# A change to a kernel

A Trainium2 kernel in raw Bass. Each change is traced through the code before it is run; then its result is given, and at the end why.

## The inputs

From the reference program:

~~~python
kernel_name = 'mk_flamingo_gated_d2_seqx_r8_6ae345'
~~~

The reference program's inputs, by name, type and shape:

~~~text
x: float32 [16, 128, 256]
fside_S2_0: float32 [128]
ctx_2048: float32 [16, 128, 256]
mask_BxS2_bk0: bool [16, 128]
g_xattn: float32 [2]
g_ffn: float32 [2]
L0_xattn_k: float32 [16, 256]
L0_ffn_gate_w: float32 [32, 256]
L0_ffn_gate_b: float32 [32]
L0_ffn_w_gate: float32 [32, 256, 128]
L0_ffn_b_gate: float32 [32, 128]
L0_ffn_w_up: float32 [32, 256, 128]
L0_ffn_b_up: float32 [32, 128]
L0_ffn_w_down: float32 [32, 128, 256]
L0_ffn_b_down: float32 [32, 256]
L1_ffn_gate_weight: float32 [32, 256]
L1_ffn_gate_up_proj: float32 [32, 192, 256]
L1_ffn_down_proj: float32 [32, 256, 96]
~~~

## The kernel

This version passes the check below. Parts that the changes do not touch are left out, as marked.

~~~python
import concourse.bass as bass
from concourse import mybir
from contextlib import ExitStack
def kernel_body(
    nc: bass.Bass,
    x_rows: bass.AP,
    ctx_rows: bass.AP,
    ctx_cols: bass.AP,
    ctx_batch: bass.AP,
    filt: bass.AP,
    skip_cols: bass.AP,
    mask: bass.AP,
    gates: bass.AP,
    router0: bass.AP,
    router0_bias: bass.AP,
    in_bias0: bass.AP,
    down_bias0: bass.AP,
    experts0: bass.AP,
    router1: bass.AP,
    experts1: bass.AP,
    out: bass.AP,
# ... lines 22 to 28 stand in the diff
    ACT = mybir.ActivationFunctionType
    AX = mybir.AxisListType
    PE, DVE, ACTIVATION = mybir.EngineType.PE, mybir.EngineType.DVE, mybir.EngineType.Activation
    ds = bass.ds
    P = 128
    NT = x_rows.shape[1]
    D = x_rows.shape[2]
    KB = D // P
    NB = ctx_batch.shape[0]
    G = P // NB
    TOK = NT * P
    NE = experts0.shape[1]
    CH = 512
    NCH = TOK // CH
    TPC = CH // P
    BG = CH // P
    NG = NB // BG
    BODY = 4
    WR = D + NE
    WT = P + 2
    SMAX = 2 * P
    LAST = 6
    EPS = 1e-5
    LIMIT = 7.0
    ALPHA = 1.702
    NEG = 1e30
# ... lines 55 to 60 stand in the diff
        def sb(name, shape, dt=fp32):
            return ctx.enter_context(nc.sbuf_tensor(name, shape, dt))
        def sem(name):
# ... lines 64 to 66 left out
        X = sb("X", [P, NT * D])
        cols = sb("cols", [P, KB, NT, P])
        scratch = sb("scratch", [P, 4096])
# ... lines 70 to 74 left out
        prod = sb("prod", [P, KB, 1024])
# ... lines 76 to 80 left out
        stats = sb("stats", [P, NT, 6])
# ... lines 82 to 89 left out
        ones = sb("ones", [P, P])
        up = sb("up", [P, 1 + P])
        eye2 = sb("eye2", [2 * NE, NE])
        no_row = sb("no_row", [P, D])
# ... lines 94 to 98 left out
        iota_f = sb("iota_f", [P, P])
        gate_in = sb("gate_in", [P, 4])
        tg = sb("tg", [P, 4])
# ... lines 102 to 104 left out
        rt = [sb(f"rt{m}", [P, KB * NE]) for m in range(2)]
        rt_bias = sb("rt_bias", [P, NE])
        in_b = sb("in_b", [2 * NE, 2 * P])
# ... lines 108 to 116 stand in the diff
        n_e = sb("n_e", [P, NE])
        act_k = sb("act_k", [P, NT, 8])
        n_tiles = sb("n_tiles", [P, NE])
# ... lines 120 to 122 left out
        tab = sb("tab", [P, 4])
# ... lines 124 to 133 left out
        idx_y = sb("idx_y", [P, 2, 2], i32)
# ... lines 135 to 138 left out
        kv = scratch[:, :].rearrange("p (s k n) -> p s k n", s=2, k=KB)
# ... lines 140 to 144 left out
        xT_all = scratch[:, :].rearrange("p (k n) -> p k n", k=KB)
        lgT = prod[0:NE, :, :].rearrange("p k n -> p (k n)")
        lg = toep[:, :, :].rearrange("p s (t e) -> p (s t) e", e=NE)
# ... lines 148 to 154 stand in the diff
        acc1 = scratch[:, :]
        work = fold1[:, :, :].rearrange("p k n -> p (k n)")
        gmin = work[:, 0:512].rearrange("p (s t n) -> p s t n", s=2, t=2)
        umin = work[:, 512:1024].rearrange("p (s t n) -> p s t n", s=2, t=2)
        at = 4 * WR
        xt = X[:, 0:at].rearrange("p (s t n) -> p s t n", s=2, t=2)
        xT = X[:, at:at + 4 * D].rearrange("p (s n) -> p s n", s=2)
        y = X[:, at + 4 * D:at + 8 * D].rearrange("p (s t n) -> p s t n", s=2, t=2)
# ... lines 163 to 176 left out
        lg2 = lg[:, :, :].rearrange("p t e -> p (t e)")
        bank = [ctx.enter_context(nc.psum_tensor(f"bank{i}", [P, 512], fp32)) for i in range(8)]
# ... lines 179 to 186 left out
        s_const = sem("s_const")
# ... lines 188 to 193 left out
        s_sd = sem("s_sd")
        s_sums = [sem(f"s_sums{c}") for c in range(NCH)]
        s_chain = sem("s_chain")
# ... lines 197 to 208 stand in the diff
                return
            eng.wait_ge(s, n)
        def by_two(eng, step, n, peel):
            for t in range(peel):
                step(t, t % 2)
            with eng.Fori(peel // 2, n // 2, 1) as pair:
                for p in range(2):
                    step(2 * pair + p, p)
        def by_tiles(eng, m, step, lag):
            eng.wait_ge(N[m]["tab"], 1)
            more = eng.value_load(cnt_i[0:1, 0:1], min_val=0, max_val=TOK * TOPK[m] // P)
            bodies = (more + (BODY - 1)) // BODY + NE // BODY
            for v in range(8):
                step(v, v % 2, 0)
            with eng.Fori(4, bodies, 1) as q:
                for p in range(2):
                    step(2 * q + p, p, 0)
            for n in range(lag):
                step(2 * bodies + n, n % 2, n + 1)
            return bodies
        def due(v, over, lag):
            return not (isinstance(v, int) and v < lag) and over <= lag
        def experts_of(engine, v, pairs=1):
            _, values = nc.values_load_multi_w_load_instructions(
# ... lines 233 to 245 left out
        def _(sp):
            def load_experts(m, src, quarters=(0, 1, 2, 3)):
                n, width = NE // 4, src.shape[2]
                for e in [q * n for q in quarters]:
                    if m == 0 and e == NE - n:
                        sp.wait_ge(A["tp"], NT)
                    sp.dma_start(wts[:, e * width:(e + n) * width],
                                 src[:, e:e + n, :].rearrange("p e n -> p (e n)")).then_inc(s_w[m], 16)
            def experts(m):
                s = M[m]
                for c in range(NCH):
                    sp.wait_ge(N[m]["xn"], TPC * (c + 1))
# ... lines 258 to 271 stand in the diff
                for r in range(2):
                    sp.wait_ge(s[f"sc{r}"], bodies * 32)
                n = TPC * D
# ... lines 275 to 281 stand in the diff
                         bass.AP(tensor=filt.tensor, offset=1, ap=[[1, P], [P + D, NT], [1, D]])).then_inc(s_toep, 16)
            sp.dma_start(skc[:, :], skip_cols).then_inc(s_par, 16)
            sp.dma_start(gate_in[:, :], gates.partition_broadcast(P)).then_inc(s_par, 16)
            sp.dma_start(cols[:, :, :, :], ctx_cols).then_inc(s_cols, 16)
            sp.dma_start(rows[:, :], ctx_rows.rearrange("p t d -> p (t d)")).then_inc(s_ctx, 16)
            sp.dma_start(mask_u8[:, :], mask).then_inc(s_par2, 16)
            sp.dma_start(rt[0][:, :], router0).then_inc(s_par2, 16)
            sp.dma_start(rt[1][:, :], router1).then_inc(s_par2, 16)
            sp.dma_start(rt_bias[:, :], router0_bias.partition_broadcast(P)).then_inc(s_par2, 16)
# ... lines 291 to 302 stand in the diff
            for g in range(3, NG):
                load_memory(g)
            load_experts(1, experts1, (2, 3))
            experts(1)
            for c in range(NCH):
                sp.wait_ge(M[1]["x"], c + 1)
                n = TPC * D
                sp.dma_start(out.rearrange("p t d -> p (t d)")[:, c * n:(c + 1) * n], X[:, c * n:(c + 1) * n])\
                    .then_inc(s_out, 16)
            sp.wait_ge(s_out, 16 * NCH)
        @block.gpsimd
        def _(pool):
# ... lines 315 to 320 left out
            g.memset(ones[:, :], 1.0).then_inc(s_const, 1)
            g.memset(cum[:, :, :], 0.0).then_inc(s_const, 1)
            g.memset(no_row[:, :], 0.0).then_inc(s_const, 1)
            g.iota(steps_i[:, :], pattern=[[P, NT - 1]], base=P, channel_multiplier=0).then_inc(s_const, 1)
            g.iota(tile_i[:, :], pattern=[[P, 2]], base=0, channel_multiplier=1).then_inc(s_const, 1)
            g.iota(iota_i[:, :], pattern=[[1, P]], base=0, channel_multiplier=0).then_inc(s_const, 1)
            pool.wait_ge(s_zeroed, 5)
            g.affine_select(out=up[:, :], in_=up[:, :], compare_op=ALU.is_gt, fill=0.0, base=0,
                            pattern=[[1, 1 + P]], channel_multiplier=-1).then_inc(s_const, 1)
# ... lines 330 to 344 left out
            def kv_high(h, p):
                wait(pool, A["vt"], h + 1)
                wait(pool, A["y"], 4 * h - 4)
                g.tensor_tensor(
# ... lines 349 to 351 left out
                    ALU.mult).then_inc(A["kv1"], 1)
            def add_mixed(h, p):
                pool.wait_ge(A["mixed"], h + 1)
                xt = X[:, ds(h * D, D)]
                g.tensor_tensor(xt, xt, mixed[:, p, :], ALU.add).then_inc(A["x"], 1)
            def stage_a(h, p):
                kv_high(h, p)
                if not (isinstance(h, int) and h < 2):
                    add_mixed(h - 2, p)
# ... lines 361 to 364 left out
            def experts(m):
                s = M[m]
                def take_wait(n, done, before):
                    wait(pool, s[done], before)
                    g.tensor_tensor(idle[:, n:n + 1], ones[0:1, 0:1], ones[0:1, 0:1], ALU.mult).then_inc(s[done], 1)
                def gather(v, p):
# ... lines 371 to 374 left out
                    for t in range(2):
                        g.indirect_dma_start(out=xt[:, p, t, :], out_offset=None, in_=table[m],
                                             in_offset=bass.IndirectOffsetOnAxis(ap=idx_x[:, p, t:t + 1], axis=0),
                                             bounds_check=TOK - 1, oob_is_err=False).then_inc(s[f"ld{p}"], 16)
                def add_rows(v, p):
                    pool.wait_ge(s["y"], v + 1)
# ... lines 381 to 387 stand in the diff
                    if due(v, over, 1):
                        gather(v - 1, 1 - p)
                    if due(v, over, LAST):
                        add_rows(v - LAST, p)
                pool.wait_ge(N[m]["tbl"], 16 * NCH)
                pool.wait_ge(N[m]["tbw"], 16)
                pool.wait_ge(s["init"], 32)
                g.memset(xt[:, :, :, :], 0.0).then_inc(s_zeroed, 1)
# ... lines 396 to 405 left out
        def _(act):
            a = nc.scalar
            act.wait_ge(s_par, 32)
            a.activation(tg[:, :], gate_in[:, :], ACT.Tanh).then_inc(s_tanh, 1)
# ... lines 410 to 430 left out
            def stage_a(h, p):
                filter_copy(h, p)
                v_copy(h, p)
            by_two(act, stage_a, NT, 2)
            def prepare(m):
                s = N[m]
                std_of(1 + 2 * m)
                for n in range(0, NT // 2, 2):
                    act.wait_ge(s["tr"], n + 1)
# ... lines 440 to 447 stand in the diff
                    a.activation(find[:, 4 * n:4 * n + 4, 0:P], bank[n][0:NT, :].rearrange("p (e n) -> p e n", e=4),
                                 ACT.Copy).then_inc(s["ev"], 1)
                if m == 0:
                    for c in range(NCH):
                        act.wait_ge(s["cwp"], c + 1)
                        a.activation(lgT[:, c * CH:(c + 1) * CH], bank[c][0:NE, :], ACT.Copy).then_inc(s["cwt"], 1)
            def experts(m):
                s, I = M[m], INNER[m]
                def x_turned(v, p):
                    act.wait_ge(s["tx"], v + 1)
                    wait(act, s["gu"], v - 1)
                    a.activation(xT[:, p, :], bank[0][:, :], ACT.Copy).then_inc(s["xt"], 1)
                def keep_weights(v, p):
                    e = experts_of(ACTIVATION, v)
                    act.wait_ge(s[f"ld{p}"], half(v) * 32)
                    for t in range(2):
                        last = a.activation(wt_rows[:, ds(2 * v + t, 1)], xt[:, p, t, ds(e[t] + D, 1)], ACT.Copy)
                    last.then_inc(s["wr"], 1)
                    if m == 0:
                        wait(act, s["gu"], v - 1)
                        for t in range(2):
                            last = a.activation(sel[:, p, t, :], eye2[:, ds(e[t], 1)].to_broadcast([2 * NE, P]), ACT.Copy)
                        last.then_inc(s["sel"], 1)
# ... lines 471 to 484 left out
                def step(v, p, over):
# ... lines 486 to 497 left out
            for n in range(0, NT // 2, 2):
                act.wait_ge(C["tr"], n + 1)
                for k in range(KB):
                    mm = a.activation(by_batch(n, k), turned(n, k), ACT.Copy)
# ... lines 502 to 516 left out
        def _(pe):
            t_ = nc.tensor
            def transposes(s, free, t, p, n_free):
                pe.wait_ge(s["xn"], t + 1)
                wait(pe, free, n_free)
                for k in range(KB):
                    mm = t_.transpose(bank[4 + p][:, k * P:(k + 1) * P], xn[:, p, k * P:(k + 1) * P], ident[:, :])
# ... lines 524 to 532 left out
            def conv(h, p):
                pe.wait_ge(A["tp"], h + 1)
                for n in range(4):
# ... lines 536 to 541 left out
                    for k in range(lh + 1):
                        mm = t_.matmul(bank[n][:, :], toep[:, p, (lh - k) * P:(lh - k + 1) * P],
                                       kv[:, p, k, half * 512:(half + 1) * 512], start=(k == 0), stop=(k == lh))
                    mm.then_inc(A["y"], 1)
            def gather_i(h, p):
# ... lines 547 to 554 left out
                t_.matmul(bank[7][:, 0:D], same_b[:, :], skipv[:, p, :], start=True, stop=True).then_inc(A["out"], 1)
            sA = {"xn": A["vn"], "tr": A["tr"]}
            def stage_a(h, p):
                if not (isinstance(h, int) and h > NT - 3):
                    transposes(sA, A["vt"], h + 2, p, h + 1)
                if not (isinstance(h, int) and h > NT - 2):
                    conv(h + 1, 1 - p)
                gather_i(h, p)
# ... lines 563 to 567 left out
            for h in range(2):
                stage_a(h, h)
            with pe.Fori(1, NT // 2 - 1, 1) as pair:
                for p in range(2):
# ... lines 572 to 579 stand in the diff
                        for k in range(KB):
                            mm = t_.transpose(bank[4 + n % 4][:, (2 * k + t) * P:(2 * k + t + 1) * P],
                                              kept[:, 2 * n + t, k * P:(k + 1) * P], ident[:, :])
# ... lines 583 to 601 stand in the diff
                        pe.wait_ge(s["tt"], 1)
                    for i in range(4):
                        mm = t_.matmul(bank[n][0:NT, i * P:(i + 1) * P], steps[:, :, 4 * n + i], up[:, 1:1 + P],
                                       start=True, stop=True)
                    mm.then_inc(s["fd"], 1)
                pe.wait_ge(s["ev"], NE // 4)
                t_.matmul(bank[5][0:NT, 0:NE], up[0:NT, 0:NT], find[:, :, P - 1], start=True, stop=True)\
                    .then_inc(s["pd"], 1)
                pe.wait_ge(s["tt"], 2)
# ... lines 611 to 613 left out
                t_.matmul(bank[6][:, :], ones[:, :], spread[:, :, :].rearrange("p n q -> p (n q)"), start=True, stop=True)\
                    .then_inc(s["tp"], 1)
                if m == 0:
                    pe.wait_ge(s["cw"], 1)
                    for t in range(NT):
                        c, n = divmod(t, TPC)
                        mm = t_.matmul(bank[c][0:NE, n * P:(n + 1) * P], cw[:, t * NE:(t + 1) * NE], ident[:, :],
# ... lines 621 to 642 stand in the diff
                    for t in range(2):
                        mm = t_.matmul(bank[1][:, t * WT:(t + 1) * WT], marks[:, p, t, :], big[0:NT, ds(e[t] * WT, WT)],
                                       start=True, stop=True)
                    mm.then_inc(s["fnd"], 1)
                def x_turn(v, p):
                    pe.wait_ge(s[f"ld{p}"], half(v) * 32)
                    wait(pe, s["xt"], v)
                    for t in range(2):
                        for k in range(KB):
                            mm = t_.transpose(bank[0][:, (t * KB + k) * P:(t * KB + k + 1) * P],
                                              xt[:, p, t, k * P:(k + 1) * P], ident[:, :])
                    mm.then_inc(s["tx"], 1)
                def gate_up(v, p, e):
                    pe.wait_ge(s["xt"], v + 1)
# ... lines 657 to 663 left out
                    for t in range(2):
                        dst = bank[2 + p][:, t * 2 * P:t * 2 * P + 2 * I]
                        if m == 0:
                            t_.matmul(dst, sel[:, p, t, :], in_bp[:, :], start=True, stop=False)
                        for k in range(KB):
                            mm = t_.matmul(dst, xT[:, p, (t * KB + k) * P:(t * KB + k + 1) * P],
                                           wts[:, ds(e[t] * width + k * 2 * I, 2 * I)], start=(m == 1 and k == 0), stop=(k == KB - 1))
                    mm.then_inc(s["gu"], 1)
                def h_turn(v, p):
                    pe.wait_ge(s["h"], v + 1)
                    wait(pe, s["htc"], v - 1)
                    for t in range(2):
                        mm = t_.transpose(bank[4 + p][0:I, t * P:(t + 1) * P], hid[:, p, t, 0:I], ident[:, :])
                    mm.then_inc(s["ht"], 1)
                def down(v, p, e):
                    pe.wait_ge(s["htc"], v + 1)
                    wait(pe, s["y"], v - 1)
                    for t in range(2):
                        mm = t_.matmul(bank[6 + p][:, t * D:(t + 1) * D], hT[0:I, p, t, :],
                                       wts[0:I, ds(e[t] * width + 4 * I, D)], start=True, stop=True)
                    mm.then_inc(s["dn"], 1)
                def step(v, p, over):
# ... lines 686 to 690 left out
                    def of(lag):
                        at = 2 * (LAST - lag if due(v, over, LAST) else v - lag)
                        return e[at:at + 2]
# ... lines 694 to 697 left out
                    if due(v, over, 4):
                        gate_up(v - 4, p, of(4))
                    if due(v, over, 5):
# ... lines 701 to 707 stand in the diff
            for kind in ("xa", "xv"):
                pe.wait_ge(C[kind], NT // 4)
            for v in range(NG + 2):
                if v < NG:
                    pe.wait_ge(C["mr"], v + 1)
                    wait(pe, C["sb"], v - 1)
                    for j in range(BG):
                        b = v * BG + j
                        t_.matmul(bank[v % 2][:, j * P:(j + 1) * P], ones[0:1, :], mrow[v % 2][:, j * P:(j + 1) * P],
                                  start=True, stop=False)
                        for k in range(KB):
                            mm = t_.matmul(bank[v % 2][:, j * P:(j + 1) * P], xT_b[:, k, b, :],
                                           cols[:, k, :, b * G:(b + 1) * G], start=False, stop=(k == KB - 1))
                    mm.then_inc(C["s"], 1)
                if 1 <= v <= NG:
# ... lines 723 to 725 left out
                    for j in range(BG):
                        mm = t_.transpose(bank[2 + p][:, j * P:(j + 1) * P], prob[p][:, j * P:(j + 1) * P], ident[:, :])
                    mm.then_inc(C["at"], 1)
                if v >= 2:
# ... lines 730 to 734 left out
                    for k in range(KB):
                        for j in range(BG):
                            mm = t_.matmul(bank[4 + 2 * p + k][:, j * P:(j + 1) * P],
                                           memory[g % 3][:, j, k * P:(k + 1) * P], attnT[p][:, j * P:(j + 1) * P],
                                           start=True, stop=True)
                    mm.then_inc(C["ro"], 1)
            pe.wait_ge(C["roa"], NG)
            pe.wait_ge(C["rov"], NG)
            for n in range(NT // 2):
                wait(pe, C["x"], n - 3)
                for t in range(2):
                    for k in range(KB):
                        mm = t_.transpose(bank[n % 4][:, (t * KB + k) * P:(t * KB + k + 1) * P],
                                          roT[:, k, 2 * n + t, :], ident[:, :])
                mm.then_inc(C["fx"], 1)
# ... lines 750 to 752 left out
        def _(dve):
            v = nc.vector
            chain = [0]
            def link(ins):
# ... lines 757 to 766 stand in the diff
                v.tensor_scalar(var_e[:, :], mv[:, 1:2 * NT:2], EPS, None, ALU.add).then_inc(s_var, 1)
                dve.wait_ge(s_sd, n + 1)
                link(v.reciprocal(rstd[:, :], std[:, :]))
                link(v.tensor_tensor(newt[:, :], rstd[:, :], rstd[:, :], ALU.mult))
                link(v.tensor_tensor(newt[:, :], newt[:, :], var_e[:, :], ALU.mult))
                link(v.tensor_scalar(newt[:, :], newt[:, :], -0.5, 1.5, ALU.mult, ALU.add))
                link(v.tensor_tensor(rstd[:, :], rstd[:, :], newt[:, :], ALU.mult))
            def normalise(s, t, p, free, n_free):
                wait(dve, free, n_free)
                v.tensor_scalar(xn[:, p, :], X[:, ds(t * D, D)], mv[:, ds(2 * t, 1)], rstd[:, ds(t, 1)],
                                ALU.subtract, ALU.mult).then_inc(s["xn"], 1)
            def normalise_all(s):
                for t in range(NT):
                    v.tensor_scalar(kept[:, t, :], X[:, t * D:(t + 1) * D], mv[:, 2 * t:2 * t + 1], rstd[:, t:t + 1],
                                    ALU.subtract, ALU.mult).then_inc(s["xn"], 1)
            dve.wait_ge(s_x, 16)
            token_stats(0)
            dve.wait_ge(s_const, 11)
# ... lines 785 to 790 left out
            v.tensor_scalar(in_b[:, P:2 * P], in_b[:, P:2 * P], 1.0, None, ALU.add).then_inc(s_bias, 1)
# ... lines 792 to 815 left out
            def mix_out(h, p):
# ... lines 817 to 821 left out
                v.scalar_tensor_tensor(out=mixed[:, p, :], in0=bank[6][:, 0:D], scalar=tg[:, 0:1],
                                       in1=mixed[:, p, :], op0=ALU.mult, op1=ALU.add).then_inc(A["mixed"], 1)
            def times_x1(h, p):
                for n in range(4):
# ... lines 826 to 828 left out
                    v.tensor_tensor(
# ... lines 830 to 833 left out
                        ALU.mult).then_inc(A["z"], 1)
                    if half:
# ... lines 836 to 838 left out
                        v.tensor_tensor(fold1[:, lh, :].rearrange("p (b n) -> p b n", b=NB), z[:, :, 0, :],
                                        z[:, :, 1, :], ALU.add).then_inc(A["f1"], 1)
                for lh in range(KB):
# ... lines 842 to 844 left out
                    v.tensor_tensor(fold2[:, lh, :].rearrange("p (i b j) -> p i b j", i=2, b=NB), z[:, 0, :, :, :],
                                    z[:, 1, :, :, :], ALU.add).then_inc(A["f2"], 1)
            def stage_a(h, p):
                static = isinstance(h, int)
                if not (static and h > NT - 3):
# ... lines 850 to 855 stand in the diff
                    skip_rows(h + 1, 1 - p)
                times_x1(h, p)
            dve.wait_ge(s_par, 32)
            dve.wait_ge(s_ctx, 16)
            for h in range(2):
                v_rows(h, h)
            skip_rows(0, 0)
            dve.wait_ge(s_cols, 16)
# ... lines 864 to 876 stand in the diff
                s, K = N[m], TOPK[m]
                token_stats(1 + 2 * m)
                normalise_all(s)
                for n in range(1, NT // 2, 2):
                    dve.wait_ge(s["tr"], n + 1)
                    v.tensor_copy(xT_all[:, :, 2 * n * P:2 * (n + 1) * P],
# ... lines 883 to 911 stand in the diff
                    link(v.reciprocal(row2[:, :], row1[:, :]))
                    link(v.tensor_tensor(tcum[:, :, :], top[:, :, :], over_k(row2[:, :], K), ALU.mult))
                    for k in range(1, K):
# ... lines 915 to 941 stand in the diff
                                     steps_f[:, :].unsqueeze(1).to_broadcast([P, NE, NT - 1]), ALU.is_gt))
                link(v.tensor_reduce(n_tiles[:, :], wide, AX.X, ALU.add))
                link(v.tensor_scalar(n_tiles[:, :], n_tiles[:, :], 1.0, None, ALU.add))
                H, shift, c = NE // 2, 1, 0
                link(v.tensor_copy(cum[:, 0, H:H + NE], n_tiles[:, :]))
                while shift < NE:
                    link(v.tensor_tensor(cum[:, 1 - c, H:H + NE], cum[:, c, H:H + NE], cum[:, c, H - shift:H - shift + NE],
                                         ALU.add))
# ... lines 950 to 959 left out
                link(v.tensor_scalar(past[:, :], past[:, :], float(P), None, ALU.mult))
                link(v.tensor_scalar(tab[:, 2:4], tab[:, 2:4], NE - 0.5, float(TOK), ALU.is_gt, ALU.mult))
                link(v.tensor_tensor(tab[:, 2:4], tab[:, 2:4], past[:, :], ALU.add))
                v.tensor_tensor(spread[:, :, :], ident[:, :].unsqueeze(1).to_broadcast([P, 4, P]),
                                tab[:, :].unsqueeze(2).to_broadcast([P, 4, P]), ALU.mult).then_inc(s["tb"], 1)
                dve.wait_ge(s["tbl"], 16 * NCH)
                link(v.memset(find[:, :, P + 1:P + 2], 1.0))
                link(v.memset(find[0:1, :, P + 1:P + 2], 0.0))
                for n in range(1, NE // 4, 2):
# ... lines 969 to 977 stand in the diff
                dve.wait_ge(s["tp"], 1)
                v.tensor_copy(tab_i[:, :], bank[6][0:1, 0:SMAX])
                v.tensor_copy(base[:, :], bank[6][:, SMAX:2 * SMAX])
                link(v.tensor_scalar(place[:, :], bank[6][:, SMAX:2 * SMAX], tile_f[:, 0:1], None, ALU.add))
# ... lines 982 to 993 stand in the diff
                    e = experts_of(DVE, v_)
                    wait(dve, s["fnd"], v_ - 1)
                    for t in range(2):
                        last = v.tensor_scalar(marks[:, p, t, :], iota_f[0:NT, :], base[0:NT, ds(2 * v_ + t, 1)],
                                               starts[:, ds(e[t], 1)], ALU.add, ALU.is_ge)
                    last.then_inc(s["mark"], 1)
                def index(v_, p):
                    at = bank[1][:, 0:2 * WT].rearrange("p (t n) -> p t n", t=2)
                    dve.wait_ge(s["fnd"], v_ + 1)
                    v.tensor_tensor(seek[:, p, :], place[:, ds(2 * v_, 2)], at[:, :, P], ALU.subtract).then_inc(s["fx"], 1)
                    dve.wait_ge(s["fx"], 3 * v_ + 1)
                    v.tensor_tensor(compared[:, p, :, :], at[:, :, 0:P],
                                    seek[:, p, :].unsqueeze(2).to_broadcast([P, 2, P]), ALU.is_le).then_inc(s["fx"], 1)
                    dve.wait_ge(s["fx"], 3 * v_ + 2)
                    v.tensor_reduce(found[:, p, :], compared[:, p, :, :], AX.X, ALU.add).then_inc(s["fx"], 1)
                    dve.wait_ge(s["fx"], 3 * v_ + 3)
                    wait(dve, s[f"ld{p}"], 32 * (half(v_) - 1))
                    v.scalar_tensor_tensor(out=idx_x[:, p, :], in0=found[:, p, :], scalar=float(NT),
                                           in1=at[:, :, P + 1], op0=ALU.mult, op1=ALU.add).then_inc(s["ix"], 1)
                    v.scalar_tensor_tensor(out=idx_rows[:, ds(2 * v_, 2)], in0=found[:, p, :], scalar=float(NT),
                                           in1=at[:, :, P + 1], op0=ALU.mult, op1=ALU.add).then_inc(s["ir"], 1)
# ... lines 1015 to 1035 left out
                def weigh(v_, p):
# ... lines 1037 to 1042 left out
                    for t in range(2):
                        last = v.tensor_scalar(y[:, p, t, :], bank[6 + p][:, t * D:(t + 1) * D],
                                               wt_rows[:, ds(2 * v_ + t, 1)], None, ALU.mult)
                    last.then_inc(s["y"], 1)
                def step(v_, p, over):
# ... lines 1048 to 1057 left out
                dve.wait_ge(s["init"], 32)
                by_tiles(dve, m, step, LAST)
                n = TPC * D
# ... lines 1061 to 1068 stand in the diff
            normalise_all(C)
            for n in range(1, NT // 2, 2):
                dve.wait_ge(C["tr"], n + 1)
                for k in range(KB):
                    last = v.tensor_copy(by_batch(n, k), turned(n, k))
                last.then_inc(C["xv"], 1)
# ... lines 1075 to 1077 left out
            for w in range(NG + 2):
                if w < NG:
                    of = slice(w * BG, (w + 1) * BG)
                    dve.wait_ge(C["s"], w + 1)
                    wait(dve, C["at"], w - 1)
                    link(v.tensor_reduce(smax[:, of], by_four(bank[w % 2][:, :]), AX.X, ALU.max))
                    v.tensor_tensor(by_four(prob[w % 2]), by_four(bank[w % 2][:, :]),
                                    smax[:, of].unsqueeze(2).to_broadcast(each), ALU.subtract).then_inc(C["sb"], 1)
                if 1 <= w <= NG:
# ... lines 1087 to 1089 left out
                    link(v.reciprocal(rinv[:, of], psum_row[:, of]))
                    link(v.tensor_tensor(rinv[:, of], rinv[:, of], valid_t[:, of], ALU.mult))
                    v.tensor_tensor(by_four(prob[g % 2]), by_four(prob[g % 2]),
                                    rinv[:, of].unsqueeze(2).to_broadcast(each), ALU.mult).then_inc(C["a"], 1)
                if w >= 2:
                    dve.wait_ge(C["ro"], w - 1)
                    v.tensor_copy(*readout_of(w - 2, 1)).then_inc(C["rov"], 1)
            for n in range(NT // 2):
# ... lines 1098 to 1104 stand in the diff
    import numpy as np
    import concourse.bacc as bacc
    from concourse.bass_utils import run_bass_kernel_spmd as run
    a = {k: np.asarray(v) for k, v in inputs.items()}
    x, c = a["x"], a["ctx_2048"]
    B, S, D = x.shape
    NT = a["L0_xattn_k"].shape[0]
    G = S // NT
    P, KB, E = 128, D // 128, a["L0_ffn_gate_w"].shape[0]
# ... lines 1114 to 1149 left out
~~~

## The check

Each version is built for the chip and then run in the instruction-level simulator with its race detector on. The run must end, and the outputs must be finite and agree with the reference within bounds. A version can fail by a data race, a semaphore race, a deadlock, NaN or inf, wrong values, a read of memory that it has not written, or a refusal by the build. The simulator fills memory that was never written with NaN and refuses most reads of bytes that still belong to an earlier tile.

## Change 1, to the kernel above

~~~diff
--- before.py
+++ after.py
@@ -22,7 +22,6 @@
 ):
     fp32 = mybir.dt.float32
     fp32r = mybir.dt.float32r
-    u32 = mybir.dt.uint32
     i32 = mybir.dt.int32
     u8 = mybir.dt.uint8
     ALU = mybir.AluOpType
@@ -55,6 +54,8 @@
     TOPK = (4, 8)
     THRESHOLD = 0.8
     INNER = (128, 96)
+    NONE = (-3e38, -1.0)
+    GONE = (3e38, -2.0)
     SCALE = float(D) ** -0.5
     ctx = ExitStack()
     with ctx:
@@ -108,9 +109,6 @@
         in_bp = sb("in_bp", [2 * NE, 2 * P], fp32r)
         down_b = sb("down_b", [NE, D])
         top = sb("top", [P, NT, 8])
-        top_i = sb("top_i", [P, NT, 8], u32)
-        top_f = sb("top_f", [P, NT, 8])
-        tw = sb("tw", [P, NT, 8])
         tcum = sb("tcum", [P, NT, 8])
         row1 = sb("row1", [P, NT])
         row2 = sb("row2", [P, NT])
@@ -148,7 +146,8 @@
         mask_e = skipv[:, :, :].rearrange("p s n -> p (s n)")
         steps = vT[:, :, :, :].rearrange("p s k (t e) -> p (s k t) e", e=NE)
         cw = fold2[:, :, :].rearrange("p k n -> p (k n)")
-        one_hot = scratch[:, :]
+        routed = scratch[:, 0:NT * (NE + 8)].rearrange("p (t e) -> p t e", t=NT)
+        taken = scratch[:, NT * (NE + 8):2 * NT * (NE + 8)].rearrange("p (t e) -> p t e", t=NT)
         xT_b = scratch[:, :].rearrange("p (k b s) -> p k b s", k=KB, b=NB)
         one_hot_2 = fold1[:, :, :].rearrange("p k n -> p (k n)")
         spread = one_hot_2[:, 512:1024].rearrange("p (n q) -> p n q", n=4)
@@ -197,12 +196,12 @@
         s_zeroed = sem("s_zeroed")
         A = sems("A", "flip turned tp vn skv tr vt kv0 kv1 y z f1 f2 out mix mixed x")
         N = [sems(f"N{m}", "xn tr xa xv l e0 e1 mk df cw tot tt fd ev pd tb tp tab tbl tbw"
-                  + (" cwp cwt bd bdx" if m == 0 else "")) for m in range(2)]
+                  + (" cwp cwt bd" if m == 0 else "")) for m in range(2)]
         M = [sems(f"M{m}", "init mark fnd fx idx idy ix ir ld0 ld1 tx wr xt gu sig h ht htc dn y sc0 sc1 "
                   "x" + (" sel gmin umin gs" if m == 0 else "")) for m in range(2)]
         C = sems("C", "xn tr xa xv s mr sb e a at atc ro rov roa fx x")
         table = [nc.dram_tensor(f"table{m}", (TOK, WR), fp32, kind="Internal").ap() for m in range(2)]
-        acc = [nc.dram_tensor(f"acc{r}", (TOK, D), fp32, kind="Internal").ap() for r in range(2)]
+        acc = [[nc.dram_tensor(f"acc{m}{r}", (TOK, D), fp32, kind="Internal").ap() for r in range(2)] for m in range(2)]
         block = ctx.enter_context(nc.Block())
         def wait(eng, s, n):
             if isinstance(n, int) and n <= 0:
@@ -258,14 +257,10 @@
                     rows_of = table[m][:, :].rearrange("(p t) n -> p t n", t=NT)
                     sp.dma_start(rows_of[:, TPC * c:TPC * (c + 1), 0:D], kept[:, TPC * c:TPC * (c + 1), :])\
                         .then_inc(N[m]["tbl"], 16)
-                sp.dma_start(acc[1][0:TOK, :].rearrange("(p t) d -> p t d", t=NT),
-                             no_row[:, :].unsqueeze(1).to_broadcast([P, NT, D])).then_inc(s["init"], 16)
+                sp.dma_start(acc[m][0].rearrange("(p t) d -> p (t d)", t=NT), X[:, :]).then_inc(s["init"], 16)
                 sp.wait_ge(N[m]["cw"], 1)
                 sp.dma_start(rows_of[:, :, D:WR], cw[:, :].rearrange("p (t e) -> p t e", t=NT))\
                     .then_inc(N[m]["tbw"], 16)
-                if m == 0:
-                    sp.wait_ge(N[m]["bdx"], NT // 2)
-                sp.dma_start(acc[0][0:TOK, :].rearrange("(p t) d -> p (t d)", t=NT), X[:, :]).then_inc(s["init"], 16)
                 sp.wait_ge(N[m]["tab"], 1)
                 more = sp.value_load(cnt_i[0:1, 0:1], min_val=0, max_val=TOK * TOPK[m] // P)
                 bodies = (more + (BODY - 1)) // BODY + NE // BODY
@@ -275,7 +270,7 @@
                 for c in range(NCH):
                     at = slice(c * n, (c + 1) * n)
                     for r, dst in enumerate((X, acc1)):
-                        sp.dma_start(dst[:, at], acc[r][0:TOK, :].rearrange("(p t) d -> p (t d)", t=NT)[:, at])\
+                        sp.dma_start(dst[:, at], acc[m][r].rearrange("(p t) d -> p (t d)", t=NT)[:, at])\
                             .then_inc(s_sums[c], 16)
             sp.dma_start(X[:, :], x_rows.rearrange("p t d -> p (t d)")).then_inc(s_x, 16)
             sp.dma_start(toep_all[:, :, :],
@@ -291,12 +286,18 @@
             for n in range(2):
                 sp.dma_start(in_b[n * NE:(n + 1) * NE, :], in_bias0).then_inc(s_par2, 16)
             sp.dma_start(down_b[:, :], down_bias0).then_inc(s_par2, 16)
-            load_experts(0, experts0)
+            load_experts(0, experts0, (0, 1))
+            sp.wait_ge(s_const, 11)
+            for m in range(2):
+                sp.dma_start(acc[m][1].rearrange("(p t) d -> p t d", t=NT),
+                             no_row[:, :].unsqueeze(1).to_broadcast([P, NT, D])).then_inc(M[m]["init"], 16)
+            load_experts(0, experts0, (2, 3))
             experts(0)
             def load_memory(g):
                 wait(sp, C["ro"], g - 2)
                 sp.dma_start(memory[g % 3], ctx_batch[g * BG:(g + 1) * BG, :, :].rearrange("b s d -> s b d"))\
                     .then_inc(s_mem[g % 3], 16)
+            sp.wait_ge(N[0]["bd"], NT // 2)
             for g in range(3):
                 load_memory(g)
             load_experts(1, experts1, (0, 1))
@@ -381,7 +382,7 @@
                     for t in range(2):
                         wait(pool, s[f"sc{t}"], 16 * v)
                         take_wait(1, "idy", 2 * v + t)
-                        g.indirect_dma_start(out=acc[t], out_offset=bass.IndirectOffsetOnAxis(ap=idx_y[:, p, t:t + 1], axis=0),
+                        g.indirect_dma_start(out=acc[m][t], out_offset=bass.IndirectOffsetOnAxis(ap=idx_y[:, p, t:t + 1], axis=0),
                                              in_=y[:, p, t, :], in_offset=None, bounds_check=TOK - 1,
                                              oob_is_err=False, compute_op=ALU.add).then_inc(s[f"sc{t}"], 16)
                 def step(v, p, over):
@@ -440,8 +441,7 @@
                     a.activation(xT_all[:, :, 2 * n * P:2 * (n + 1) * P],
                                  bank[4 + n % 4][:, :].rearrange("p (k n) -> p k n", k=KB), ACT.Copy).then_inc(s["xa"], 1)
                 act.wait_ge(s["e0"], 1)
-                exps = tw[:, :, 0:4] if m == 0 else lg2
-                a.activation(exps, exps, ACT.Exp).then_inc(s["e1"], 1)
+                a.activation(lg2, lg2, ACT.Exp).then_inc(s["e1"], 1)
                 act.wait_ge(s["tbl"], 16 * NCH)
                 for n in range(0, NE // 4, 2):
                     act.wait_ge(s["fd"], n + 1)
@@ -572,8 +572,10 @@
                     stage_a(2 * pair + p, p)
             for h in range(NT - 2, NT):
                 stage_a(h, h % 2)
-            def all_transposes(s):
+            def all_transposes(s, then=None):
                 for n in range(NT // 2):
+                    if then and n >= 2:
+                        then(n - 2)
                     pe.wait_ge(s["xn"], 2 * n + 2)
                     wait(pe, s["xv" if n % 2 else "xa"], n // 2 - 1)
                     for t in range(2):
@@ -583,19 +585,18 @@
                     mm.then_inc(s["tr"], 1)
             def prepare(m):
                 s = N[m]
-                all_transposes(s)
-                for t in range(NT):
-                    n = t // 2
+                def logits(n):
                     pe.wait_ge(s["xv" if n % 2 else "xa"], n // 2 + 1)
-                    for k in range(KB):
-                        mm = t_.matmul(bank[0][:, t * NE:(t + 1) * NE], xT_all[:, k, t * P:(t + 1) * P],
-                                       rt[m][:, k * NE:(k + 1) * NE], start=(k == 0), stop=(k == KB - 1))
-                mm.then_inc(s["l"], 1)
+                    for t in range(2 * n, 2 * n + 2):
+                        for k in range(KB):
+                            mm = t_.matmul(bank[0][:, t * NE:(t + 1) * NE], xT_all[:, k, t * P:(t + 1) * P],
+                                           rt[m][:, k * NE:(k + 1) * NE], start=(k == 0), stop=(k == KB - 1))
+                    return mm
+                all_transposes(s, logits)
+                logits(NT // 2 - 2)
+                logits(NT // 2 - 1).then_inc(s["l"], 1)
                 pe.wait_ge(s["mk"], 1)
-                for t in range(NT):
-                    mm = t_.matmul(bank[4][:, 0:NE], ones[:, :], mask_e[:, t * NE:(t + 1) * NE], start=(t == 0),
-                                   stop=(t == NT - 1))
-                mm.then_inc(s["tot"], 1)
+                t_.matmul(bank[4][:, :], ones[:, :], mask_e[:, :], start=True, stop=True).then_inc(s["tot"], 1)
                 pe.wait_ge(s["df"], 1)
                 for n in range(NE // 4):
                     if n == 4:
@@ -621,22 +622,13 @@
                                        start=True, stop=True)
                         if n == TPC - 1:
                             mm.then_inc(s["cwp"], 1)
-                    pe.wait_ge(s["cwt"], NCH)
-                    pe.wait_ge(s["tab"], 1)
-                    for n in range(NT // 2):
-                        wait(pe, s["bdx"], n - 1)
-                        for t in range(2):
-                            at = (2 * n + t) * P
-                            mm = t_.matmul(bank[4 + n % 2][:, t * D:(t + 1) * D], lgT[:, at:at + P], down_b[:, :],
-                                           start=True, stop=True)
-                        mm.then_inc(s["bd"], 1)
-                    pe.wait_ge(s["bdx"], NT // 2)
             def experts(m):
                 s, I = M[m], INNER[m]
                 width = 4 * I + D
                 pe.wait_ge(s_w[m], 16 * (NE // 8))
                 if m == 0:
                     pe.wait_ge(s_bias, 3)
+                    pe.wait_ge(N[m]["cwt"], NCH)
                 def find_rows(v, p, e):
                     pe.wait_ge(s["mark"], v + 1)
                     wait(pe, s["ir"], v)
@@ -701,7 +693,15 @@
                         h_turn(v - 5, 1 - p)
                     if due(v, over, 6):
                         down(v - 6, p, of(6))
-                by_tiles(pe, m, step, LAST)
+                bodies = by_tiles(pe, m, step, LAST)
+                if m == 0:
+                    pe.wait_ge(s["y"], 2 * bodies)
+                    for n in range(NT // 2):
+                        for t in range(2):
+                            at = (2 * n + t) * P
+                            mm = t_.matmul(bank[n][:, t * D:(t + 1) * D], lgT[:, at:at + P], down_b[:, :],
+                                           start=True, stop=True)
+                        mm.then_inc(N[m]["bd"], 1)
             prepare(0)
             experts(0)
             all_transposes(C)
@@ -757,10 +757,13 @@
                 chain[0] += 1
                 ins.then_inc(s_chain, 1)
                 dve.wait_ge(s_chain, chain[0])
+            def moments(tiles):
+                for t in tiles:
+                    v.bn_stats(stats[:, t, :], X[:, t * D:(t + 1) * D])
             def token_stats(n):
-                for t in range(NT):
-                    last = v.bn_stats(stats[:, t, :], X[:, t * D:(t + 1) * D])
-                link(last)
+                if n == 0:
+                    moments(range(NT))
+                link(v.memset(row2[:, :], 0.0))
                 for t in range(NT):
                     last = v.bn_aggr(mv[:, 2 * t:2 * t + 2], stats[:, t, :])
                 link(last)
@@ -850,6 +853,9 @@
                     v_rows(h + 2, p)
                 if not (static and h > NT - 2):
                     kv_low(h + 1, 1 - p)
+                if not (static and h < 4):
+                    dve.wait_ge(A["x"], h - 3)
+                    v.bn_stats(stats[:, ds(h - 4, 1), :].rearrange("p a n -> p (a n)"), X[:, ds((h - 4) * D, D)])
                 if not (static and h < 1):
                     mix_out(h - 1, 1 - p)
                 if not (static and h > NT - 2):
@@ -864,13 +870,16 @@
             kv_low(0, 0)
             for h in range(2):
                 stage_a(h, h)
-            with dve.Fori(1, NT // 2 - 1, 1) as pair:
+            for h in range(2, 6):
+                stage_a(h, h % 2)
+            with dve.Fori(3, NT // 2 - 1, 1) as pair:
                 for p in range(2):
                     stage_a(2 * pair + p, p)
             for h in range(NT - 2, NT):
                 stage_a(h, h % 2)
             mix_out(NT - 1, 1)
             dve.wait_ge(A["x"], NT)
+            moments(range(NT - 4, NT))
             def over_k(a, k):
                 return a.unsqueeze(2).to_broadcast([P, NT, k])
             def prepare(m):
@@ -883,29 +892,24 @@
                                   bank[4 + n % 4][:, :].rearrange("p (k n) -> p k n", k=KB)).then_inc(s["xv"], 1)
                 dve.wait_ge(s["l"], 1)
                 logits = bank[0][:, :].rearrange("p (t e) -> p t e", t=NT)
+                values = routed[:, :, 0:NE]
+                v.memset(routed[:, :, NE:], NONE[m])
                 if m == 0:
-                    link(v.tensor_tensor(lg[:, :, :], logits, rt_bias[:, :].unsqueeze(1).to_broadcast([P, NT, NE]), ALU.add))
+                    link(v.tensor_tensor(values, logits, rt_bias[:, :].unsqueeze(1).to_broadcast([P, NT, NE]), ALU.add))
                 else:
-                    link(v.tensor_copy(lg[:, :, :], logits))
-                if m == 1:
-                    link(v.tensor_reduce(row1[:, :], lg[:, :, :], AX.X, ALU.max))
-                    v.tensor_tensor(lg[:, :, :], lg[:, :, :], over_k(row1[:, :], NE), ALU.subtract).then_inc(s["e0"], 1)
+                    link(v.tensor_reduce(row1[:, :], logits, AX.X, ALU.max))
+                    v.tensor_tensor(lg[:, :, :], logits, over_k(row1[:, :], NE), ALU.subtract).then_inc(s["e0"], 1)
                     dve.wait_ge(s["e1"], 1)
                     link(v.tensor_reduce(row1[:, :], lg[:, :, :], AX.X, ALU.add))
                     link(v.reciprocal(row2[:, :], row1[:, :]))
-                    link(v.tensor_tensor(lg[:, :, :], lg[:, :, :], over_k(row2[:, :], NE), ALU.mult))
+                    link(v.tensor_tensor(values, lg[:, :, :], over_k(row2[:, :], NE), ALU.mult))
                 for t in range(NT):
-                    last = v.max(top[:, t, :], lg[:, t, :])
+                    last = v.max(top[:, t, :], routed[:, t, 0:NE])
                 link(last)
-                for t in range(NT):
-                    last = v.max_index(top_i[:, t, :], top[:, t, :], lg[:, t, :])
-                link(last)
-                link(v.tensor_copy(top_f[:, :, :], top_i[:, :, :]))
-                wk = tw[:, :, 0:K]
                 if m == 0:
-                    v.tensor_tensor(wk, top[:, :, 0:K], over_k(top[:, :, 0:1].rearrange("p t a -> p (t a)"), K),
-                                    ALU.subtract).then_inc(s["e0"], 1)
-                    dve.wait_ge(s["e1"], 1)
+                    v.tensor_tensor(lg[:, :, :], values, over_k(top[:, :, 0], NE), ALU.subtract).then_inc(s["e0"], 1)
+                    dve.wait_ge(s["e0"], 1)
+                    link(v.memset(top[:, :, K:8], NONE[m]))
                 else:
                     link(v.tensor_reduce(row1[:, :], top[:, :, :], AX.X, ALU.add))
                     link(v.tensor_scalar(row1[:, :], row1[:, :], 1e-12, None, ALU.max))
@@ -915,27 +919,31 @@
                         link(v.tensor_tensor(tcum[:, :, k], tcum[:, :, k], tcum[:, :, k - 1], ALU.add))
                     v.memset(act_k[:, :, 0:1], 1.0)
                     link(v.tensor_scalar(act_k[:, :, 1:K], tcum[:, :, 0:K - 1], THRESHOLD, None, ALU.is_lt))
-                    v.tensor_tensor(wk, top[:, :, :], act_k[:, :, :], ALU.mult)
-                    link(v.scalar_tensor_tensor(out=top_f[:, :, :], in0=top_f[:, :, :], scalar=1.0, in1=act_k[:, :, :],
-                                                op0=ALU.add, op1=ALU.mult))
-                    link(v.tensor_scalar(top_f[:, :, :], top_f[:, :, :], -1.0, None, ALU.add))
-                link(v.tensor_reduce(row1[:, :], wk, AX.X, ALU.add))
-                link(v.tensor_scalar(row1[:, :], row1[:, :], 1e-12, None, ALU.max))
-                link(v.reciprocal(row2[:, :], row1[:, :]))
-                link(v.tensor_scalar(row2[:, :], row2[:, :], tg[:, 2 + m:3 + m], None, ALU.mult))
-                link(v.tensor_tensor(wk, wk, over_k(row2[:, :], K), ALU.mult))
-                hot = one_hot[:, 0:NT * K * NE].rearrange("p (t k e) -> p t k e", t=NT, k=K)
-                full = [P, NT, K, NE]
-                link(v.tensor_tensor(hot, iota_f[:, 0:NE].unsqueeze(1).unsqueeze(1).to_broadcast(full),
-                                     top_f[:, :, 0:K].unsqueeze(3).to_broadcast(full), ALU.is_equal))
+                    link(v.tensor_tensor(top[:, :, :], top[:, :, :], act_k[:, :, :], ALU.mult))
+                    link(v.scalar_tensor_tensor(out=top[:, :, :], in0=act_k[:, :, :], scalar=NONE[m], in1=top[:, :, :],
+                                                op0=ALU.add, op1=ALU.add))
+                for t in range(NT):
+                    last = v.match_replace(taken[:, t, :], top[:, t, :], routed[:, t, :], GONE[m])
+                link(last)
                 mask3 = mask_e[:, :].rearrange("p (t e) -> p t e", t=NT)
-                v.tensor_reduce(mask3, hot.rearrange("p t k e -> p t e k"), AX.X, ALU.add).then_inc(s["mk"], 1)
+                v.tensor_tensor(mask3, taken[:, :, 0:NE], values, ALU.not_equal).then_inc(s["mk"], 1)
+                dve.wait_ge(s["mk"], 1)
                 dve.wait_ge(s["mk"], 1)
                 v.tensor_copy(steps[:, 0, :], mask3[:, 0, :])
                 v.tensor_tensor(steps[:, 1:NT, :], mask3[:, 1:NT, :], mask3[:, 0:NT - 1, :], ALU.subtract)\
                     .then_inc(s["df"], 1)
+                if m == 0:
+                    dve.wait_ge(s["e1"], 1)
+                cw3 = cw[:, :].rearrange("p (t e) -> p t e", t=NT)
+                link(v.tensor_tensor(cw3, lg[:, :, :] if m == 0 else values, mask3, ALU.mult))
+                link(v.tensor_reduce(row1[:, :], cw3, AX.X, ALU.add))
+                link(v.tensor_scalar(row1[:, :], row1[:, :], 1e-12, None, ALU.max))
+                link(v.reciprocal(row2[:, :], row1[:, :]))
+                link(v.tensor_scalar(row2[:, :], row2[:, :], tg[:, 2 + m:3 + m], None, ALU.mult))
+                v.tensor_tensor(cw3, cw3, over_k(row2[:, :], NE), ALU.mult).then_inc(s["cw"], 1)
                 dve.wait_ge(s["tot"], 1)
-                v.tensor_copy(n_e[:, :], bank[4][:, 0:NE]).then_inc(s["tt"], 1)
+                v.tensor_reduce(n_e[:, :], bank[4][:, :].rearrange("p (t e) -> p e t", t=NT), AX.X, ALU.add)\
+                    .then_inc(s["tt"], 1)
                 dve.wait_ge(s["tt"], 1)
                 wide = one_hot_2[:, 0:NE * (NT - 1)].rearrange("p (e n) -> p e n", e=NE)
                 link(v.tensor_tensor(wide, n_e[:, :].unsqueeze(2).to_broadcast([P, NE, NT - 1]),
@@ -969,9 +977,6 @@
                     dve.wait_ge(s["fd"], n + 1)
                     v.tensor_copy(find[:, 4 * n:4 * n + 4, 0:P],
                                   bank[n][0:NT, :].rearrange("p (e n) -> p e n", e=4)).then_inc(s["ev"], 1)
-                link(v.tensor_tensor(hot, hot, wk.unsqueeze(3).to_broadcast(full), ALU.mult))
-                v.tensor_reduce(cw[:, :].rearrange("p (t e) -> p t e", t=NT), hot.rearrange("p t k e -> p t e k"),
-                                AX.X, ALU.add).then_inc(s["cw"], 1)
                 dve.wait_ge(s["pd"], 1)
                 v.tensor_copy(find[:, :, P], bank[5][0:NT, 0:NE]).then_inc(s["tt"], 1)
                 v.tensor_scalar(cnt_i[:, :], cum[0:1, c, H + NE - 1:H + NE], float(-NE), None, ALU.add)
@@ -982,12 +987,6 @@
                 dve.wait_ge(s["pd"], 2)
                 v.tensor_copy(starts[:, :], bank[5][0:NT, NE:2 * NE]).then_inc(s["tab"], 1)
                 dve.wait_ge(s["tab"], 1)
-                if m == 0:
-                    for n in range(NT // 2):
-                        dve.wait_ge(s["bd"], n + 1)
-                        xt = X[:, 2 * n * D:2 * (n + 1) * D]
-                        v.tensor_tensor(xt, xt, bank[4 + n % 2][:, :], ALU.add).then_inc(s["bdx"], 1)
-                    dve.wait_ge(s["bdx"], NT // 2)
             def experts(m):
                 s, I = M[m], INNER[m]
                 def mark(v_, p):
@@ -1061,8 +1060,17 @@
                 for c in range(NCH):
                     at = slice(c * n, (c + 1) * n)
                     dve.wait_ge(s_sums[c], 32 * (m + 1))
-                    v.tensor_tensor(X[:, at], X[:, at], acc1[:, at], ALU.add).then_inc(s["x"], 1)
-                dve.wait_ge(s["x"], NCH)
+                    last = v.tensor_tensor(X[:, at], X[:, at], acc1[:, at], ALU.add)
+                    if m == 0:
+                        link(last)
+                        for q in range(2 * c, 2 * c + 2):
+                            dve.wait_ge(N[m]["bd"], q + 1)
+                            xt_ = X[:, q * CH:(q + 1) * CH]
+                            last = v.tensor_tensor(xt_, xt_, bank[q][:, :], ALU.add)
+                        link(last)
+                        moments(range(c * TPC, (c + 1) * TPC))
+                    else:
+                        last.then_inc(s["x"], 1)
             prepare(0)
             experts(0)
             token_stats(2)
@@ -1098,7 +1106,11 @@
                 dve.wait_ge(C["fx"], n + 1)
                 xt = X[:, 2 * n * D:2 * (n + 1) * D]
                 v.tensor_tensor(xt, xt, bank[n % 4][:, :], ALU.add).then_inc(C["x"], 1)
+                if n >= 1:
+                    dve.wait_ge(C["x"], n)
+                    moments(range(2 * n - 2, 2 * n))
             dve.wait_ge(C["x"], NT // 2)
+            moments(range(NT - 2, NT))
             prepare(1)
             experts(1)
 def kernel(**inputs):
~~~

### Trace

1. The diff, in order.
- Names: `u32`, `top_i`, `top_f`, `tw` go. `NONE` and `GONE` come. `one_hot` becomes `routed` and `taken` in `scratch`.
- Semaphores and DRAM: `bdx` goes; `acc` becomes `acc[m][r]`.
- SP: zero fill of `acc[m][1]` moves early for both m; `acc[m][0]` is filled from X before `cw`; a `bd` wait precedes `load_memory`.
- Pool: scatter goes to `acc[m][t]`. ACT: Exp on `lg2` for both m.
- PE: logits interleave with transposes; `tot` is one 512-column matmul into bank 4; the `bd` matmuls move after `by_tiles`, into banks 0..7; the `cwt` wait moves to `experts`.
- DVE: `bn_stats` is spread over phases; selection uses `match_replace`; `cw` is computed before `tot`; the bias banks are added after the sums.

2. Sizes. Bank 0 holds NT*NE = 512 columns, and `X[:, q*CH:(q+1)*CH]` for q to 7 covers 4096 = NT*D. With NT=16, NE=32 and D=256, `routed` is 16*40 = 640 columns and `taken` ends at 1280, below 4096. SBUF shrinks.

3. Does `routed` overwrite `xT_all` while PE reads it? Both lie in `scratch`. The first write, `v.memset(routed[:, :, NE:], NONE[m])`, follows `dve.wait_ge(s["l"], 1)`. That increment is on the last matmul of `logits(7)`. The Trainium skill (TensorE: Matmul & The Clock Gate) says matmuls start and complete in program order, so all reads of `xT_all` are over. Each logits group waited for its xa or xv copy, so those writers are over too.

4. PE interleave. At n=0 and 1 only transposes run. At n=2, `then(0)` waits xa≥1, given by ACT after tr≥1. At n=5, `then(3)` waits xv≥2, from n=3's copy. At n=7, `then(5)` waits xv≥3. The tail does `logits(6)` with xa≥4 and `logits(7)` with xv≥4. Each of ACT and DVE makes four copies. Bank 4+n%4 is reused at n=4 after xa≥1, n=0's copy. Is bank 0 still being read when `logits(0)` writes it? DVE's reads of banks 0..3 in the first phase, and of `bank[n % 4]` before `prepare(1)`, precede its xn increments, which PE waits for. No cycle and no collision.

5. Selection, m=0. Pads are eight values of -3e38; `top[:, :, 4:8]` becomes -3e38 after `dve.wait_ge(s["e0"], 1)`. `match_replace` finds the four winners among the values and the four fillers among the pads, so no real expert is hit by a filler. ±3e38 is finite in fp32. `not_equal` over 0:NE gives exactly the winners.
`lg` becomes values minus maximum; ACT exponentiates all of it in place after e0. DVE touches `lg` again only after e1≥1. Masked exp over its sum equals the old softmax over four.

6. Selection, m=1. `top*act_k`, then `(act_k + -1) + top`: active gives 0+top exactly; inactive gives -1+0 = -1. At most seven are inactive, with eight pads at -1; probabilities are non-negative. GONE = -2 differs from every value. The old weight was active probability over the active sum times the gate; `cw3` computes the same. The `act_k` memset is covered by the next `link` on a FIFO engine whose later instruction signals.

7. `tot`. mask_e has 2*D = 512 columns; `ones` by `mask_e` gives per-(t,e) column sums in all of bank 4. The reduce over `"p (t e) -> p e t"` gives `n_e`. Bank 4's old readers ended before logits(4) and logits(0). PE writes bank 4 again at n==4 only after tt≥1. One PSUM input, fp32 to SBUF: legal.

8. Does the earlier `cw` make a cycle? DVE waits e1, which needs only e0 from DVE. PE's `tot` needs mk, already given. SP's fill of `acc[m][0]` needs xn≥16 only. `cw` in fold2 is written after DVE's earlier work; PE's m=0 readers and the m=0 table DMA precede experts(0). No cycle.

9. DRAM init. `sp.wait_ge(s_const, 11)` is the same value DVE waits for before using constants; the `no_row` memset is one of those. The last DMA before it shares no semaphore. `M[m]["init"]` gets 16 early and 16 from X; both consumers wait only for 32. The Trainium skill (DMA: Bandwidth & Descriptors) warns of partial counts with two DMAs on one semaphore; waiting for the full total avoids that. X is copied after xn≥16, which follows all of Pool's `add_mixed` or the readout additions. Writes to X as `xt` and `y` wait init≥32; `xT` follows a gather.

10. First-phase `bn_stats`. Steps: h=0,1; 2..5 unrolled; the loop gives pairs 3..6, h=6..13; then 14 and 15. Statistics run for h=4..15, tiles 0..11, and `moments(range(NT - 4, NT))` does 12..15. At h=4 the wait is A["x"]≥1, at h=9 it is 6, at 15 it is 12: each is tile h-4's addition. Can it lock? `add_mixed(h-4)` runs in Pool's step h-2. It needs mixed≥h-3, given by `mix_out(h-4)` in DVE step h-3, and `kv_high(h-2)` needs vt≥h-1, from rows DVE made at step h-4. Both are earlier. No lock.

11. `token_stats` chains `memset(row2)` so that the preceding `bn_stats` are complete before `bn_aggr`. For n=1 the data is from step 10, for n=2 from `experts(0)`, for n=3 from the readout loop: at n=1, C["x"]≥1 and tiles 0,1; at n=7, tiles 12,13; then 14,15 after 8. All sixteen are fresh each time. `row2` has no live value there.

12. Late `bd`. PE waits `s["y"] >= 2 * bodies`. `by_tiles` runs 8 peeled steps, then 2 per q up to bodies: 2*bodies steps, one y each. The last y follows the reads of banks 6/7, and through h, htc, xt and ir those of banks 0..5. So all eight banks are free. `cwt`≥4 before the first expert matmul keeps ACT's reads of banks 0..3 clear, and `tab`≥1 in `by_tiles` keeps DVE's reads of 5 and 6 clear.

13. DVE adds: c=0 uses q=0,1 with bd≥1 and 2; c=3 uses q=6,7 with bd≥7 and 8. X chunks [1024c, 1024c+1024) match. `link` separates the sum from the bias addition and that from `moments`. PE's next bank writes, `all_transposes(C)`, wait for C["xn"], after all reads. `cw` carries the gate already, so the bias is scaled as before, only added later.

14. Does `lgT`, in `prod`, survive experts(0)? The printed expert buffers lie in X, fold1 and named tensors; several view definitions are left out, so a hidden alias of `prod` cannot be excluded. SP's new wait bd≥8 before `load_memory` protects the next reuse. SP can reach it: PE's bd needs y, not SP's later work.

15. Removed increments: M[0]["x"] now gets none. The printed SP waits only for M[1]["x"], still incremented. Both `bdx` waits are gone with it. Left-out lines cannot be checked for either.

16. Weighing. No printed access is unordered and the arithmetic matches. The riskiest new access is PE's write of banks 0..7 after the experts, closed by `pe.wait_ge(s["y"], 2 * bodies)`. The residual risk is an unseen alias of `prod`. The forecast is a pass.

Verdict before the run: it passes the check (chance of passing: 83 in 100).

### Result

The version passed the check.

## Why change 1 passed

A near version failed with a data race:

~~~text
RaceCondition: Single-core race (core 0)
WRITE(prod) without proper synchronization with prior op READ(prod) which is PE instruction #974, but this WRITE is only synchronized with PE instructions through #973. The current op is SDMA packets on HWDGE queue of SP (qSPDynamicHW) engines 0,1,2,3,4,5,6,7,8,9,10,11,12,13,14,15 (#34 on engine 0).
Prior Instruction I-3654 :  PE Matmult wait:S[M0_y]>=R[PE_tmp_3195] out=[dt.float32@bank0_set:[[512, 128], [1, 256]]] in=[dt.float32@down_b_set:[[256, 32], [1, 256]], dt.float32@prod_set:[[2048, 32], [1, 128]]] start_tensor_calc=True stop_tensor_calc=True tile_size=(32, 128) tile_position=(0, 0) 
[cut]
~~~

From that version to this one:

~~~diff
--- before.py
+++ after.py
@@ -298,4 +298,5 @@
                 sp.dma_start(memory[g % 3], ctx_batch[g * BG:(g + 1) * BG, :, :].rearrange("b s d -> s b d"))\
                     .then_inc(s_mem[g % 3], 16)
+            sp.wait_ge(N[0]["bd"], NT // 2)
             for g in range(3):
                 load_memory(g)
~~~

The easiest place to break is the end of `lgT`'s life. `lgT` is a view of `prod`. The change moves the `down_b` matmuls that read it from before the experts to after `pe.wait_ge(s["y"], 2 * bodies)`. SP then runs on to `load_memory`, where `wait(sp, C["ro"], g - 2)` returns at once for g = 0, 1 and 2, since the count is at most 0. The waits on `sc0` and `sc1` at the end of SP's `experts(0)` follow the scatters, hence `y` and the experts' matmuls, but not the new ones behind them.

The added `sp.wait_ge(N[0]["bd"], NT // 2)` closes this: each of the 8 bank groups increments `bd`, the last after its final read of `lgT`.

The near version lacks only that line. Its message names a WRITE of `prod` by DMA packets of SP's queue against PE instruction #974, ordered only through #973. The printed prior matmul, I-3654, waits on `M0_y`, reads `down_b` and 32 partitions of `prod`, and writes bank 0: the first `bd` matmul. The writer is likely one of the first three memory loads; the message does not name its source, and the definition of `memory` is left out. The deciding rule, that a write needs a wait covering every earlier read of its bytes by another engine, comes from the code and the message.

On a chip. No chip run of this version is shown, and a pass in the simulator leaves that open.

The trace in hindsight. The forecast was right. Step 14 decided it: "SP's new wait bd≥8 before `load_memory` protects the next reuse" is the closing line, and step 12 shows that PE can reach the eight increments.

One count is false: step 15 says "Both `bdx` waits are gone", but the diff removes four, one on SP, two on PE and one on DVE; nothing in the verdict rests on it. Step 16 named the bank writes as "the riskiest new access", while the near run fails on `prod`; that ranking was a misjudgement, though its line does close the banks.

The reuse in step 14 rested on left-out view definitions; the message confirms that an SP DMA writes `prod` later. The pass settles, for the simulator, the doubt about an alias during the experts and step 15's doubt about unseen waits on the dropped increments.

To carry over. When a late read of a buffer is moved behind a loop, check the next DMA that reuses those bytes: its waits must cover the moved read itself, not only the loop's results, and a helper that skips counts of 0 or less gives no order on its first trips.
